# Attention front end: order of the batch-0 transpose and Q/K projection jobs, with matching placement of the layer-norm statistics steps

A Trainium2 kernel in raw Bass, reviewed for correctness before it was run.

## The reference

~~~python
import numpy as np
import jax
import jax.numpy as jnp
def _softmax(x, axis=-1):
    return jax.nn.softmax(x, axis=axis)
def _gelu(x):
    return jax.nn.gelu(x, approximate=True)
def _silu(x):
    return jax.nn.silu(x)
def _sigmoid(x):
    return jax.nn.sigmoid(x)
def _layernorm(x, axis=-1, eps=1e-05):
    m = jnp.mean(x, axis=axis, keepdims=True)
    v = jnp.var(x, axis=axis, keepdims=True)
    return (x - m) / jnp.sqrt(v + eps)
def _scatter_add(tgt, idx, src, axis=0):
    return tgt.at[idx].add(src)
def _segment_sum(src, seg, n):
    return jax.ops.segment_sum(src, seg, n)
kernel_name = 'mk_cond_seq_d1_seqx_r4_319652'
def setup_inputs(seed: int=0):
    np.random.seed(seed)
    _w = jnp.asarray
    def _rec_inputs():
        import jax
        import jax.numpy as jnp
        _rk = jax.random.key(seed)
        x = -0.0002928 + 1 * jax.random.normal(jax.random.fold_in(_rk, 1), (2, 1024, 256), jnp.float32)
        _lenS = 1024 - jax.random.randint(jax.random.fold_in(_rk, 7), (2,), 0, max(1, 1024 // 4) + 1, jnp.int32)
        _lenS2 = 1024 - jax.random.randint(jax.random.fold_in(_rk, 8), (2,), 0, max(1, 1024 // 4) + 1, jnp.int32)
        cond_1024 = 0.000887014 + 1.03683 * jax.random.normal(jax.random.fold_in(_rk, 11), (2, 256), jnp.float32)
        return (x, cond_1024)
    x, cond_1024 = _rec_inputs()
    def _L0_cond_setup():
        import math
        import jax, jax.numpy as jnp
        import numpy as np
        D_MODEL = 256
        N_HEADS = 16
        FFN_DIM = 1024
        EPS = 1e-05
        def _layernorm(x, w, b):
            mu = jnp.mean(x, axis=-1, keepdims=True)
            var = jnp.var(x, axis=-1, keepdims=True)
            return (x - mu) * jax.lax.rsqrt(var + EPS) * w + b
        def _modulate(x, shift, scale):
            return x * (1.0 + scale[:, None, :]) + shift[:, None, :]
        key = jax.random.key(seed)
        ks = jax.random.split(key, 16)
        B, S, D, F = (2, 512, D_MODEL, FFN_DIM)
        s = 0.02
        return {'x': jax.random.normal(ks[0], (B, S, D), jnp.float32), 't_emb': jax.random.normal(ks[1], (B, D), jnp.float32), 'ln1_w': jnp.ones((D,), jnp.float32), 'ln1_b': jnp.zeros((D,), jnp.float32), 'ln2_w': jnp.ones((D,), jnp.float32), 'ln2_b': jnp.zeros((D,), jnp.float32), 'wq': jax.random.normal(ks[2], (D, D), jnp.float32) * s, 'bq': jnp.zeros((D,), jnp.float32), 'wk': jax.random.normal(ks[3], (D, D), jnp.float32) * s, 'bk': jnp.zeros((D,), jnp.float32), 'wv': jax.random.normal(ks[4], (D, D), jnp.float32) * s, 'bv': jnp.zeros((D,), jnp.float32), 'wo': jax.random.normal(ks[5], (D, D), jnp.float32) * s, 'bo': jnp.zeros((D,), jnp.float32), 'wt_attn': jax.random.normal(ks[6], (D, 2 * D), jnp.float32) * s, 'bt_attn': jnp.zeros((2 * D,), jnp.float32), 'wt_ffn': jax.random.normal(ks[7], (D, 2 * D), jnp.float32) * s, 'bt_ffn': jnp.zeros((2 * D,), jnp.float32), 'w1': jax.random.normal(ks[8], (D, F), jnp.float32) * s, 'b1': jnp.zeros((F,), jnp.float32), 'w2': jax.random.normal(ks[9], (F, D), jnp.float32) * s, 'b2': jnp.zeros((D,), jnp.float32)}
    _L0_cond_all = _L0_cond_setup()
    _L0_cond_in = {k: v for k, v in _L0_cond_all.items() if k in ('ln1_w', 'ln1_b', 'ln2_w', 'ln2_b', 'wq', 'bq', 'wk', 'bk', 'wv', 'bv', 'wo', 'bo', 'wt_attn', 'bt_attn', 'wt_ffn', 'bt_ffn', 'w1', 'b1', 'w2', 'b2')}
    del _L0_cond_all
    return {'x': x, 'cond_1024': cond_1024, 'L0_cond_ln1_w': _L0_cond_in['ln1_w'], 'L0_cond_ln1_b': _L0_cond_in['ln1_b'], 'L0_cond_ln2_w': _L0_cond_in['ln2_w'], 'L0_cond_ln2_b': _L0_cond_in['ln2_b'], 'L0_cond_wq': _L0_cond_in['wq'], 'L0_cond_bq': _L0_cond_in['bq'], 'L0_cond_wk': _L0_cond_in['wk'], 'L0_cond_bk': _L0_cond_in['bk'], 'L0_cond_wv': _L0_cond_in['wv'], 'L0_cond_bv': _L0_cond_in['bv'], 'L0_cond_wo': _L0_cond_in['wo'], 'L0_cond_bo': _L0_cond_in['bo'], 'L0_cond_wt_attn': _L0_cond_in['wt_attn'], 'L0_cond_bt_attn': _L0_cond_in['bt_attn'], 'L0_cond_wt_ffn': _L0_cond_in['wt_ffn'], 'L0_cond_bt_ffn': _L0_cond_in['bt_ffn'], 'L0_cond_w1': _L0_cond_in['w1'], 'L0_cond_b1': _L0_cond_in['b1'], 'L0_cond_w2': _L0_cond_in['w2'], 'L0_cond_b2': _L0_cond_in['b2']}
def reference(x, cond_1024, L0_cond_ln1_w, L0_cond_ln1_b, L0_cond_ln2_w, L0_cond_ln2_b, L0_cond_wq, L0_cond_bq, L0_cond_wk, L0_cond_bk, L0_cond_wv, L0_cond_bv, L0_cond_wo, L0_cond_bo, L0_cond_wt_attn, L0_cond_bt_attn, L0_cond_wt_ffn, L0_cond_bt_ffn, L0_cond_w1, L0_cond_b1, L0_cond_w2, L0_cond_b2):
    import jax
    import jax.numpy as jnp
    def _L0_cond_ref(x, t_emb, ln1_w, ln1_b, ln2_w, ln2_b, wq, bq, wk, bk, wv, bv, wo, bo, wt_attn, bt_attn, wt_ffn, bt_ffn, w1, b1, w2, b2):
        import math
        import jax, jax.numpy as jnp
        import numpy as np
        D_MODEL = 256
        N_HEADS = 16
        FFN_DIM = 1024
        EPS = 1e-05
        def _layernorm(x, w, b):
            mu = jnp.mean(x, axis=-1, keepdims=True)
            var = jnp.var(x, axis=-1, keepdims=True)
            return (x - mu) * jax.lax.rsqrt(var + EPS) * w + b
        def _modulate(x, shift, scale):
            return x * (1.0 + scale[:, None, :]) + shift[:, None, :]
        B, S, D = x.shape
        H = N_HEADS
        hd = D // H
        residual = x
        xn = _layernorm(x, ln1_w, ln1_b)
        t_attn = t_emb @ wt_attn + bt_attn
        shift_a, scale_a = jnp.split(t_attn, 2, axis=-1)
        xn = _modulate(xn, shift_a, scale_a)
        q = (xn @ wq + bq).reshape(B, S, H, hd).transpose(0, 2, 1, 3)
        k = (xn @ wk + bk).reshape(B, S, H, hd).transpose(0, 2, 1, 3)
        v = (xn @ wv + bv).reshape(B, S, H, hd).transpose(0, 2, 1, 3)
        scores = jnp.einsum('bhqd,bhkd->bhqk', q, k) / math.sqrt(hd)
        attn = jax.nn.softmax(scores, axis=-1)
        out = jnp.einsum('bhqk,bhkd->bhqd', attn, v)
        out = out.transpose(0, 2, 1, 3).reshape(B, S, D)
        x = residual + (out @ wo + bo)
        residual = x
        xn = _layernorm(x, ln2_w, ln2_b)
        t_ffn = t_emb @ wt_ffn + bt_ffn
        shift_f, scale_f = jnp.split(t_ffn, 2, axis=-1)
        xn = _modulate(xn, shift_f, scale_f)
        h = jax.nn.gelu(xn @ w1 + b1, approximate=False)
        x = residual + (h @ w2 + b2)
        return x
    x = _L0_cond_ref(x, cond_1024, L0_cond_ln1_w, L0_cond_ln1_b, L0_cond_ln2_w, L0_cond_ln2_b, L0_cond_wq, L0_cond_bq, L0_cond_wk, L0_cond_bk, L0_cond_wv, L0_cond_bv, L0_cond_wo, L0_cond_bo, L0_cond_wt_attn, L0_cond_bt_attn, L0_cond_wt_ffn, L0_cond_bt_ffn, L0_cond_w1, L0_cond_b1, L0_cond_w2, L0_cond_b2)
    return x
_drawn_inputs = setup_inputs
def setup_inputs(seed=0):
    import zlib
    import numpy as np
    out = dict(_drawn_inputs(seed))
    spreads = {'L0_cond_ln1_w': (1.0, 0.6),
     'L0_cond_ln1_b': (0.0, 0.726),
     'L0_cond_ln2_w': (1.0, 0.6),
     'L0_cond_ln2_b': (0.0, 0.73),
     'L0_cond_bq': (0.0, 0.8),
     'L0_cond_bk': (0.0, 0.8),
     'L0_cond_bv': (0.0, 0.271),
     'L0_cond_bo': (0.0, 0.1),
     'L0_cond_bt_attn': (0.0, 0.748),
     'L0_cond_bt_ffn': (0.0, 0.482),
     'L0_cond_b1': (0.0, 0.1),
     'L0_cond_b2': (0.0, 0.1)}
    factors = {'L0_cond_wq': 8.0, 'L0_cond_wk': 8.0}
    for name, (base, spread) in spreads.items():
        noise = np.random.default_rng([zlib.crc32(name.encode()), seed]).standard_normal(out[name].shape)
        drawn = base * np.exp(spread * noise) if base else spread * noise
        out[name] = jnp.asarray(drawn.astype(out[name].dtype))
    for name, factor in factors.items():
        out[name] = (out[name] * factor).astype(out[name].dtype)
    return out
~~~

## The kernel before

This version passed the check below.

Parts that the change does not touch are left out, as marked.

~~~python
from contextlib import ExitStack
import concourse.bass as bass
from concourse import mybir
F32 = mybir.dt.float32
F32R = mybir.dt.float32r
BF16 = mybir.dt.bfloat16
ACT = mybir.ActivationFunctionType
ALU = mybir.AluOpType
AX_X = mybir.AxisListType.X
P = 128
EPS = 1e-5
TERMS = [(0, 0), (0, 1), (1, 0), (0, 2), (2, 0), (1, 1)]
LN_W, LN_B, BT, COND, BQ, BK, B1, B2 = (0, 12), (2, 14), (4, 16), 8, 20, 22, 24, 32
NFIRST, NCOLS = 12, 34
def layer_program(nc, x, cond, ln1_w, ln1_b, ln2_w, ln2_b, wq, bq, wk, bk, wv, bv, wo, bo,
                  wt_attn, bt_attn, wt_ffn, bt_ffn, w1, b1, w2, b2, out):
    B, S, D = x.shape
    F = w1.shape[1]
    H = 16
    HD = D // H
    DC = D // P
    FC = F // P
    NT = B * S // P
    TB = S // P
    HG = 4
    NG = B * H // HG
    VW = HD + 1
    NTERM = len(TERMS)
    KS = NTERM * HD
    SLOTS = 3
    HS = S // 512
    STEPS = HS * TB
    TG = B * S // 512
    SCALE = float(HD) ** -0.5
# ... lines 35 to 37 left out
    with ExitStack() as ctx:
        def sb(name, shape, dt):
            return ctx.enter_context(nc.sbuf_tensor(name, shape, dt))
        def sem(name):
            return ctx.enter_context(nc.semaphore(name))
# ... lines 43 to 60 left out
        bn = sb("bn", [P, NT, 6], F32)
        mean_var = sb("mean_var", [P, NT, 2], F32)
        eps_col = sb("eps_col", [P, 1], F32)
        std = sb("std", [P, NT + 1], F32)
        rstd = sb("rstd", [P, NT], F32)
        rest = sb("rest", [P, 2, 512], F32)
        row_max = sb("row_max", [P, 2, TB], F32)
        neg_max = sb("neg_max", [P, 2, 2, TB], BF16)
        neg_max_t = sb("neg_max_t", [16, HG, P], BF16)
        rsum = sb("rsum", [P, 4 * HG], F32)
        with ExitStack() as first_use:
            def sb1(name, shape, dt):
                return first_use.enter_context(nc.sbuf_tensor(name, shape, dt))
            wt_sb = sb1("wt_sb", [P, 2, DC, 2 * D], F32)
            v_all = sb1("v_all", [P, NG, TB, HG * VW], F32)
            work = sb1("work", [P, 4096], F32)
            parts = sb1("parts", [P, 2 * 3, B * DC * S], BF16)
            stack = sb1("stack", [P, SLOTS * HG * 2, S], BF16)
        w1_low = sb("w1_low", [P, DC, F], F32R)
        w2_low = sb("w2_low", [P, FC, D], F32R)
        sb("unused_of_v_all", [P, 8 * D + NG * TB * HG * VW - 2 * DC * F], F32)
        HID_RING = 4
        hid_full = sb("hid_full", [P, HID_RING, 512], F32)
        mlp_out_t = sb("mlp_out_t", [P, DC, 512], F32)
        sb("unused_of_work", [P, 4096 - (HID_RING + DC) * 512], F32)
        w1_high = sb("w1_high", [P, DC, F], F32R)
        w2_high = sb("w2_high", [P, FC, D], F32R)
        attn_t = sb("attn_t", [P, 2, DC, 512], F32)
        xhat2 = sb("xhat2", [P, 2, 4, D], F32)
        xn2_high = sb("xn2_high", [P, DC, TG * 512], F32R)
        after_slot = {name: sb(name, [P, 8 * 512], F32R) for name in
                      sorted(("hid_high", "hid_low", "xn2_low"),
                             key=lambda n: (NG - 3 + ("xn2_low", "hid_high", "hid_low").index(n)) % SLOTS)}
        hid_high = after_slot["hid_high"][:, :].rearrange("p (f t) -> p f t", f=FC)
        hid_low = after_slot["hid_low"][:, :].rearrange("p (f t) -> p f t", f=FC)
        xn2_low = after_slot["xn2_low"][:, :].rearrange("p (c t) -> p c t", c=DC)
        first_rows, other_rows = rest[0:NFIRST, 0, 0:P], rest[0:NCOLS - NFIRST, 1, 0:P]
        out_t = rest[:, 0, :]
        xn_t = work[:, :].rearrange("p (c t) -> p c t", c=DC)
        probs = work[:, :].rearrange("p (a j q) -> p a j q", a=2, j=HG)
        xhat = attn_sb[:, :, :, :, :].rearrange("p n t o f -> p (n t o f)").rearrange("p (t d) -> p t d", d=D)
        attn_out = attn_sb[:, :, :, :, :]
        psum = ctx.enter_context(nc.psum_tensor("psum", [P, 8, 512], F32))
        ST_BANK, PV_BANK, MISC_BANK = 4, 6, 7
        first_rows_in, other_rows_in = sem("first_rows_in"), sem("other_rows_in")
        wt_in = [sem("wt_attn_in"), sem("wt_ffn_in")]
        x_in = [sem(f"x_in{tg}") for tg in range(TG)]
        wqk_in, wv_in, late_in = sem("wqk_in"), sem("wv_in"), sem("late_in")
        bv_wide_made, bv_in = sem("bv_wide_made"), sem("bv_in")
        ident_made, ones_made, v_ones_made = sem("ident_made"), sem("ones_made"), sem("v_ones_made")
        cols_psum, cols_ready = sem("cols_psum"), sem("cols_ready")
        mod_psum, mod_step = sem("mod_psum"), sem("mod_step")
        stats_step, var_ready, std_ready, rstd_ready = (
            sem("stats_step"), sem("var_ready"), sem("std_ready"), sem("rstd_ready"))
        xhat_ready, xn_ready = sem("xhat_ready"), sem("xn_ready")
        a_psum = sem("a_psum")
        high_ready, rest_ready, mid_ready, parts_ready = (
            sem("high_ready"), sem("rest_ready"), sem("mid_ready"), sem("parts_ready"))
        full_ready = sem("full_ready")
        v_ready = sem("v_ready")
        stack_in = [sem(f"stack_in{j}") for j in range(HG)]
        smax_psum, smax_read, neg_ready = sem("smax_psum"), sem("smax_read"), sem("neg_ready")
        row_max_done, neg_high = sem("row_max_done"), sem("neg_high")
        misc_psum = sem("misc_psum")
        neg_t_ready = sem("neg_t_ready")
        max_row_in = [sem(f"max_row_in{j}") for j in range(HG)]
        st_psum, probs_ready = sem("st_psum"), sem("probs_ready")
        pv_step = sem("pv_step")
        v_group_ready, out_t_ready = sem("v_group_ready"), sem("out_t_ready")
        rsum_ready, attn_ready = sem("rsum_ready"), sem("attn_ready")
        bo_added, w_high_made, w_split = sem("bo_added"), sem("w_high_made"), sem("w_split")
        c_psum = sem("c_psum")
        attn_t_ready, x1_ready = sem("attn_t_ready"), sem("x1_ready")
        stats2_step, var2_ready, std2_ready, rstd2_ready = (
            sem("stats2_step"), sem("var2_ready"), sem("std2_ready"), sem("rstd2_ready"))
        xhat2_ready, xn2_full_ready, xn2_high_ready, xn2_ready = (
            sem("xhat2_ready"), sem("xn2_full_ready"), sem("xn2_high_ready"), sem("xn2_ready"))
        hid_psum, hid_full_ready, hid_high_ready, hid_ready = (
            sem("hid_psum"), sem("hid_full_ready"), sem("hid_high_ready"), sem("hid_ready"))
        mlp_out_psum, mlp_out_t_ready = sem("mlp_out_psum"), sem("mlp_out_t_ready")
        out_psum, out_ready, out_stored = sem("out_psum"), sem("out_ready"), sem("out_stored")
        a_jobs = []
        for b in range(B):
            tgs = range(b * TG // B, (b + 1) * TG // B)
            a_jobs += [("T", b, tg, c) for tg in tgs for c in range(DC)]
            for c in range(DC):
                a_jobs += [(kind, b, tg, c) for tg in tgs for kind in "QK"]
            a_jobs += [("V", b, tg, pair) for tg in tgs for pair in range(2)]
        EARLY = (HG + 1) * TB - 2
        A_RING = 3
        JOBS_BEFORE = 11
        JOB_COST = {"T": 1, "Q": 4, "K": 4, "V": 4}
        def tiles_by(i):
            def cost(jobs):
                return sum(JOB_COST[job[0]] for job in jobs[JOBS_BEFORE:])
            return EARLY * cost(a_jobs[:i]) // cost(a_jobs[:-1])
        def early_tiles(i):
            return range(tiles_by(max(i - 1, 0)), tiles_by(i))
        a_index = {job: i for i, job in enumerate(a_jobs)}
        qk_jobs = [job for job in a_jobs if job[0] in "QK"]
        def jobs(*names):
            return [(name[0], int(name[1]), c) for name in names for c in range(2)]
        A_OF_GROUP_6 = [("A", 2, 0), ("A", 3, 0)]
        c_early = {0: jobs("A0"), 1: jobs("A1"), 2: [("O", 0, 0)], 3: [("O", 0, 1)], 4: [("O", 1, 0)],
                   5: [("O", 1, 1)], 7: A_OF_GROUP_6, 9: [("T", 0, 0)], 10: [("T", 0, 1)],
                   11: [("T", 1, 0)], 12: [("T", 1, 1)]}
        DEV2_STEP = 7
        HIDDEN_STEPS = {13: 0, 14: 1}
        c_middle_a, c_middle_o, c_late = [("A", 2, 1), ("A", 3, 1)], jobs("O2", "O3"), jobs("T2", "T3")
        c_order = [job for step in c_early for job in c_early[step]] + c_middle_a + c_middle_o + c_late
        c_index = {job: i for i, job in enumerate(c_order)}
        def c_bank(kind, tg, c):
            if (kind, tg, c) in A_OF_GROUP_6:
                return tg % 2
            if tg < 2:
                return c
            return (6 if kind == "T" or tg == 3 else 4) + c
        LAST_MAX_STEP = (NG - 1) * STEPS - 4
        def st_bank(tile):
            return (4, 5, 2, 3)[tile % HG] if tile // HG > LAST_MAX_STEP else ST_BANK + tile % 2
        def a_read(i):
            kind, b, tg, c = a_jobs[i]
            if kind == "T":
                return xn_ready, DC * tg + c + 1
            if kind == "V":
                return v_ready, 2 * (2 * tg + c + 1)
            return high_ready if b else rest_ready, qk_jobs.index(a_jobs[i]) + 1
        def c_read(kind, tg, c):
            done = {"A": attn_t_ready, "O": x1_ready, "T": xn2_full_ready}[kind]
            return done, [x for x in c_order if x[0] == kind].index((kind, tg, c)) + 1
        def c_before(job):
            return [x for x in c_order[:c_order.index(job)] if c_bank(*x) == c_bank(*job)][-1:]
        def token_slice(b, c, tg):
            at = (b * DC + c) * S + (tg % (TG // B)) * 512
            return slice(at, at + 512)
        def head_in_stack(slot, j, side, first, size):
            return bass.ds(slot + ((2 * j + side) * S + first), size)
        def slot_of(group):
            return (group % SLOTS) * (HG * 2 * S)
        def misc_use(group, j):
            return j + 1 if group == 0 else HG + 6 * (group - 1) + j + 1 + (j >= 2)
        stack_flat = stack[:, :, :].rearrange("p a t -> p (a t)")
        parts_flat = parts[:, :, :]
        def load_x(engine, tg):
            tiles = slice(4 * tg, 4 * tg + 4)
            engine.dma_start(x_sb[:, tiles, :], x_tiles[:, tiles, :]).then_inc(x_in[tg], 16)
        block = ctx.enter_context(nc.Block())
        @block.sync
        def _(sp):
            def load_rows(rows, at, vec, landed):
                r = vec.rearrange("(r k) -> r k", k=P)
                sp.dma_start(rows[at:at + r.shape[0], :], r).then_inc(landed, 16)
            for at, vec in ((LN_W[0], ln1_w), (LN_B[0], ln1_b), (BT[0], bt_attn)):
                load_rows(first_rows, at, vec, first_rows_in)
            for dst, src in ((wq_sb, wq), (wk_sb, wk)):
                sp.dma_start(dst[:, :, :], src.rearrange("(c k) n -> k c n", k=P)).then_inc(wqk_in, 16)
            for at, vec in ((LN_W[1], ln2_w), (LN_B[1], ln2_b), (BT[1], bt_ffn), (BQ, bq), (BK, bk), (B1, b1), (B2, b2)):
                load_rows(other_rows, at - NFIRST, vec, other_rows_in)
            load_x(sp, 2)
            load_x(sp, 3)
            sp.dma_start(wt_sb[:, 1, :, :], wt_ffn.rearrange("(c k) n -> k c n", k=P)).then_inc(wt_in[1], 16)
            sp.dma_start(wv_sb[:, :, :], wv.rearrange("(c k) n -> k c n", k=P)).then_inc(wv_in, 16)
            sp.wait_ge(bv_wide_made, 1)
            for b in range(B):
                sp.dma_start(bv_wide[:, b, :, 0:HD], bv.rearrange("(h d) -> h d", d=HD).partition_broadcast(P)).then_inc(bv_in, 16)
            for dst, src in ((wo_sb, wo), (w1_sb, w1), (w2_sb, w2)):
                sp.dma_start(dst[:, :, :], src.rearrange("(c k) n -> k c n", k=P)).then_inc(late_in, 16)
            for dst, src in ((bo_all, bo),):
                sp.dma_start(dst[:, :], src.partition_broadcast(P)).then_inc(late_in, 16)
            def load_head(group, pair, odd, j):
                p0 = 64 * odd + 16 * j
                slot = (group % SLOTS) * (HG * 2)
                for t, (a, b) in enumerate(TERMS):
                    src = parts_flat[p0:p0 + HD, a:4 + b:3 + b - a, bass.ds(pair * S, S)]
                    at = slot + 2 * j
# ... lines 236 to 256 left out
            for j in range(HG):
                store_max(NG - 1, j)
            with sp.Fori(0, TG) as tg:
                for pair in range(2):
                    sp.wait_ge(out_ready, 2 + tg * 2 + (pair + 1))
                    sp.dma_start(out_tiles[:, bass.ds(tg * 4 + 2 * pair, 2), :],
                                 x_sb[:, bass.ds(tg * 4 + 2 * pair, 2), :]).then_inc(out_stored, 16)
            sp.wait_ge(out_stored, 16 * 2 * TG)
        @block.gpsimd
        def _(pool):
# ... lines 267 to 335 left out
        def _(pe):
# ... lines 337 to 393 left out
            pe.wait_ge(ident_made, 3)
            for i, (kind, b, tg, c) in enumerate(a_jobs):
                for tile in early_tiles(i):
                    if tile == 0:
# ... lines 398 to 426 left out
                last.then_inc(a_psum, 1)
            late_tiles = range(early_tiles(len(a_jobs) - 1).stop, (HG + 1) * TB)
            for i in range(len(a_jobs) - A_RING, len(a_jobs)):
                pe.wait_ge(*a_read(i))
            pe.wait_ge(ones_made, SLOTS)
# ... lines 432 to 564 left out
                        pe.wait_ge(w_split, 2)
                        pe.wait_ge(*c_read("T", 1, HIDDEN_STEPS[step]))
                        hidden_chunk(0, HIDDEN_STEPS[step])
            for group in range(NG):
                group_steps(group)
            hidden_chunk(0, 3)
            pe.wait_ge(attn_ready, 2 * NG)
            for job in c_middle_a + c_middle_o[:2]:
                c_job(*job)
            hidden_chunk(0, 4)
            for job in c_middle_o[2:]:
                c_job(*job)
            for f in range(5, FC):
                hidden_chunk(0, f)
            pe.wait_ge(x1_ready, 2 * 3)
            mlp_output(0, c_late)
            pe.wait_ge(xn2_ready, DC * TG)
            with pe.Fori(1, TG) as tg:
                for f in range(FC):
                    hidden_chunk(tg, f)
                    if f == 1:
                        mlp_back(tg - 1)
                pe.wait_ge(mlp_out_t_ready, tg * DC)
                mlp_output(tg)
            mlp_back(TG - 1)
        @block.scalar
        def _(act):
            load_x(act, 0)
            act.dma_start(first_rows[COND:COND + DC * B, :], cond.rearrange("b (c k) -> (b c) k", k=P)).then_inc(first_rows_in, 16)
            act.dma_start(wt_sb[:, 0, :, :], wt_attn.rearrange("(c k) n -> k c n", k=P)).then_inc(wt_in[0], 16)
            load_x(act, 1)
            def deviation(tg):
                act.wait_ge(var_ready, tg + 1)
                nc.scalar.activation(std[:, 4 * tg:4 * tg + 4], mean_var[:, 4 * tg:4 * tg + 4, 1],
                                     ACT.Sqrt, bias=eps_col[:, 0:1]).then_inc(std_ready, 1)
            def xn_out(tg, c, b):
                i = a_index[("T", b, tg, c)]
                act.wait_ge(a_psum, i + 1)
                nc.scalar.activation(xn_t[:, c, tg * 512:(tg + 1) * 512], psum[:, 4 + i % A_RING, :], ACT.Identity,
                                     bias=mod_add[:, 0, c, b:b + 1],
                                     scale=mod_mul[:, 0, c, b:b + 1]).then_inc(xn_ready, 1)
            def high_part(i):
                kind, b, tg, c = qk_jobs[i]
                at = a_index[qk_jobs[i]]
                act.wait_ge(a_psum, at + 1)
                if i == 0:
                    act.wait_ge(cols_ready, 2)
                col = (BQ if kind == "Q" else BK) + c
                if b:
                    act.wait_ge(parts_ready, i - 1)
                    nc.scalar.activation(rest[:, i % 2, :], psum[:, 4 + at % A_RING, :],
                                         ACT.Identity, bias=cols[:, col:col + 1]).then_inc(full_ready, 1)
                nc.scalar.activation(parts[:, 3 * (kind == "K"), token_slice(b, c, tg)], psum[:, 4 + at % A_RING, :],
                                     ACT.Identity, bias=cols[:, col:col + 1]).then_inc(high_ready, 1)
            def middle_part(i):
                kind, b, tg, c = qk_jobs[i]
                act.wait_ge(rest_ready, i + 1)
                nc.scalar.copy(parts[:, 3 * (kind == "K") + 1, token_slice(b, c, tg)],
                               rest[:, i % 2, :]).then_inc(mid_ready, 1)
            def v_out(b, tg, pair):
                at = a_index[("V", b, tg, pair)]
                act.wait_ge(a_psum, at + 1)
                if b == 0:
                    act.wait_ge(v_ones_made, 1)
                for t in range(2):
                    kc = (4 * tg + 2 * pair + t) % TB
                    dst = v_all[:, b * HG:(b + 1) * HG, kc, :].rearrange("p g (j w) -> p g j w", j=HG)
                    nc.scalar.copy(
                        dst[:, :, :, 0:HD],
                        psum[:, 4 + at % A_RING, t * D:(t + 1) * D].rearrange("p (g j d) -> p g j d", g=HG, j=HG)
                    ).then_inc(v_ready, 1)
            def turned_max(group, j):
                act.wait_ge(misc_psum, misc_use(group, j))
                if group:
                    act.wait_ge(max_row_in[j], 32 * group)
                nc.scalar.copy(neg_max_t[:, j, :], psum[0:16, MISC_BANK, 0:64].bitcast(BF16)).then_inc(neg_t_ready, 1)
            def first_turned(tile):
                if tile % TB == 3 and tile > TB:
                    turned_max(0, tile // TB - 1)
            deviation(0)
            deviation(1)
            act.wait_ge(mod_step, 5)
            for i, (kind, b, tg, c) in enumerate(a_jobs):
                for tile in early_tiles(i):
                    first_turned(tile)
                if kind == "T":
                    xn_out(tg, c, b)
                    if i == 3:
                        deviation(2)
                        deviation(3)
                if kind in "QK":
                    n = qk_jobs.index(a_jobs[i])
                    high_part(n)
                    if n % (len(qk_jobs) // B):
                        middle_part(n - 1)
                if kind == "V" and tg % (TG // B) == 0 and c == 0:
                    middle_part((b + 1) * len(qk_jobs) // B - 1)
                    if b:
                        nc.scalar.activation(std[:, NT:NT + 1], eps_col[:, 0:1], ACT.Exp)
                if kind == "V":
                    v_out(b, tg, c)
            for tile in range(early_tiles(len(a_jobs) - 1).stop, (HG + 1) * TB):
                first_turned(tile)
            def exponentials(tile):
                act.wait_ge(st_psum, tile + 1)
                nc.scalar.activation(probs[:, tile // HG % 2, tile % HG, :], psum[:, st_bank(tile), :], ACT.Exp,
                                     scale=SCALE).then_inc(probs_ready, 1)
            act.wait_ge(a_psum, len(a_jobs))
            def deviation2(b):
                act.wait_ge(var2_ready, 2 * b + 2)
                nc.scalar.activation(std[:, b * TB:(b + 1) * TB], mean_var[:, b * TB:(b + 1) * TB, 1],
                                     ACT.Sqrt, bias=eps_col[:, 0:1]).then_inc(std2_ready, 1)
            for j in range(HG):
                exponentials(j)
            for group in range(NG):
                more = group + 1 < NG
                for step in range(STEPS):
                    for j in range(HG):
                        if step + 1 < STEPS or more:
                            if j == 0 and (group or step):
                                act.wait_ge(pv_step, group * STEPS + step)
                            exponentials((group * STEPS + step + 1) * HG + j)
                        if j == 1 and step % 4 == 1 and more:
                            turned_max(group + 1, step // 4)
                        if j == 1 and step == DEV2_STEP and not more:
                            deviation2(0)
                        if step % TB == TB - 1 and j == 1:
                            half = step // TB
                            act.wait_ge(pv_step, group * STEPS + step + 1)
                            if group or half:
                                act.wait_ge(attn_ready, group * 2 + half)
                            nc.scalar.copy(out_t, psum[:, PV_BANK, :]).then_inc(out_t_ready, 1)
            def c_job(kind, tg, c):
                act.wait_ge(c_psum, c_index[kind, tg, c] + 1)
                src = psum[:, c_bank(kind, tg, c), :]
                if kind == "A":
                    nc.scalar.copy(attn_t[:, tg % 2, c, :], src).then_inc(attn_t_ready, 1)
                else:
                    act.wait_ge(xn2_ready, DC * tg + c - 1)
                    b = tg * B // TG
                    nc.scalar.activation(rest[:, c, :], src, ACT.Identity,
                                         bias=mod_add[:, 1, c, b:b + 1],
                                         scale=mod_mul[:, 1, c, b:b + 1]).then_inc(xn2_full_ready, 1)
            def hidden(tg, first=False, chunks=range(FC)):
                for f in chunks:
                    act.wait_ge(hid_psum, tg * FC + (f + 1))
                    if f >= HID_RING or not first:
                        act.wait_ge(hid_ready, tg * FC + (f + 1 - HID_RING))
                    nc.scalar.activation(hid_full[:, f % HID_RING, :], psum[:, f % 4, :], ACT.Gelu,
                                         bias=cols[:, B1 + f:B1 + f + 1]).then_inc(hid_full_ready, 1)
            def output(tg, first=False):
                for c in range(DC):
                    act.wait_ge(mlp_out_psum, tg * DC + (c + 1))
                    if c == 0 and not first:
                        act.wait_ge(out_psum, tg * 2)
                    nc.scalar.activation(mlp_out_t[:, c, :], psum[:, 4 + c, :], ACT.Identity,
                                         bias=cols[:, B2 + c:B2 + c + 1]).then_inc(mlp_out_t_ready, 1)
            hidden(0, True, range(0, 2))
            for job in c_middle_a:
                c_job(*job)
            hidden(0, True, range(2, 4))
            deviation2(1)
            hidden(0, True, range(4, FC))
            for job in c_late:
                c_job(*job)
            output(0, first=True)
            with act.Fori(1, TG) as tg:
                hidden(tg)
                output(tg)
        @block.vector
        def _(dve):
            nc.vector.memset(eps_col[:, :], EPS).then_inc(stats_step, 1)
            nc.vector.memset(rsum[:, :], 0.0).then_inc(out_ready, 2)
            def stats(tg):
                dve.wait_ge(x_in[tg], 16)
                for t in range(4 * tg, 4 * tg + 4):
                    nc.vector.bn_stats(bn[:, t, :], x_sb[:, t, :]).then_inc(stats_step, 1)
                dve.wait_ge(stats_step, 1 + 4 * (tg + 1))
                for t in range(4 * tg, 4 * tg + 4):
                    last = nc.vector.bn_aggr(mean_var[:, t, :], bn[:, t, :])
                last.then_inc(var_ready, 1)
            def normalise(tg):
                dve.wait_ge(std_ready, tg + 1)
                tiles = slice(4 * tg, 4 * tg + 4)
                nc.vector.reciprocal(rstd[:, tiles], std[:, tiles]).then_inc(rstd_ready, 1)
                dve.wait_ge(rstd_ready, tg + 1)
                for t in range(4 * tg, 4 * tg + 4):
                    nc.vector.tensor_scalar(xhat[:, t, :], x_sb[:, t, :], mean_var[:, t, 0:1],
                                            rstd[:, t:t + 1], ALU.subtract, ALU.mult).then_inc(xhat_ready, 1)
            t_mod_v = t_mod[:, :, :].rearrange("p (l s c) b -> p l s c b", l=2, s=2)
            def modulation(l):
                done = 5 * l
                dve.wait_ge(mod_psum, l + 1)
                dve.wait_ge(cols_ready, l + 1)
                nc.vector.tensor_tensor(t_mod[:, 4 * l:4 * l + 4, :],
                                        psum[:, 1 + l, 0:4 * B].rearrange("p (f b) -> p f b", b=B),
                                        cols[:, BT[l]:BT[l] + 4].unsqueeze(2).broadcast_to([P, 4, B]),
                                        ALU.add).then_inc(mod_step, 1)
                dve.wait_ge(mod_step, done + 1)
                nc.vector.tensor_scalar(mod_one[:, l, :, :], t_mod_v[:, l, 1, :, :], 1.0, None,
                                        ALU.add).then_inc(mod_step, 1)
                dve.wait_ge(mod_step, done + 2)
                for dst, at in ((mod_mul, LN_W[l]), (mod_add, LN_B[l])):
                    nc.vector.tensor_tensor(dst[:, l, :, :], mod_one[:, l, :, :],
                                            cols[:, at:at + DC].unsqueeze(2).broadcast_to([P, DC, B]),
                                            ALU.mult).then_inc(mod_step, 1)
                dve.wait_ge(mod_step, done + 4)
                nc.vector.tensor_tensor(mod_add[:, l, :, :], mod_add[:, l, :, :], t_mod_v[:, l, 0, :, :],
                                        ALU.add).then_inc(mod_step, 1)
            def columns(first, last, bank, n):
                dve.wait_ge(cols_psum, n)
                nc.vector.tensor_copy(cols[:, first:last], psum[:, bank, 0:last - first]).then_inc(cols_ready, 1)
            columns(0, NFIRST, 0, 1)
            stats(0)
            normalise(0)
            modulation(0)
            stats(1)
            normalise(1)
            columns(NFIRST, NCOLS, 3, 2)
            stats(2)
            stats(3)
            normalise(2)
            normalise(3)
            def rest_part(i):
                kind, b, tg, c = qk_jobs[i]
                at = a_index[qk_jobs[i]]
                dve.wait_ge(high_ready, i + 1)
                if i >= 2:
                    dve.wait_ge(parts_ready, i - 1)
                col = (BQ if kind == "Q" else BK) + c
                nc.vector.scalar_tensor_tensor(
                    out=rest[:, i % 2, :], in0=psum[:, 4 + at % A_RING, :], scalar=cols[:, col:col + 1],
                    in1=parts[:, 3 * (kind == "K"), token_slice(b, c, tg)],
                    op0=ALU.add, op1=ALU.subtract).then_inc(rest_ready, 1)
            def tile_max(tile, j, qc):
                dve.wait_ge(smax_psum, tile + 1)
                at = 2 * (qc % 2)
                nc.vector.reduce_max(row_max[:, j % 2, qc:qc + 1],
                                     psum[:, at:at + 2, :].rearrange("p a q -> p (a q)"), AX_X).then_inc(smax_read, 1)
            def negate(head, j):
                dve.wait_ge(smax_read, (head + 1) * TB)
                nc.vector.tensor_scalar(neg_max[:, j % 2, 0, :], row_max[:, j % 2, :], -1.0, None,
                                        ALU.mult).then_inc(neg_high, 1)
                dve.wait_ge(neg_high, head + 1)
                nc.vector.scalar_tensor_tensor(out=neg_max[:, j % 2, 1, :], in0=row_max[:, j % 2, :], scalar=-1.0,
                                               in1=neg_max[:, j % 2, 0, :], op0=ALU.mult,
                                               op1=ALU.subtract).then_inc(neg_ready, 1)
            def first_maxima(tile):
                head, qc = divmod(tile, TB)
                tile_max(tile, head % HG, qc)
                if qc == TB - 1:
                    negate(head, head % HG)
            for i, (kind, b, tg, c) in enumerate(a_jobs):
                for tile in early_tiles(i):
                    if tile == 0:
                        modulation(1)
                    first_maxima(tile)
                if kind in "QK" and b == 0:
                    rest_part(qk_jobs.index(a_jobs[i]))
            for tile in range(early_tiles(len(a_jobs) - 1).stop, (HG + 1) * TB):
                first_maxima(tile)
            def residual(tg):
                for pair in range(2):
                    dve.wait_ge(c_psum, c_index["O", tg, pair] + 1)
                    t = 4 * tg + 2 * pair
                    dve.wait_ge(bo_added, t + 2)
                    nc.vector.tensor_tensor(x_sb[:, t:t + 2, :], psum[:, c_bank("O", tg, pair), :].rearrange("p (t d) -> p t d", d=D),
                                            x_sb[:, t:t + 2, :], ALU.add).then_inc(x1_ready, 1)
                dve.wait_ge(x1_ready, 2 * tg + 2)
                for t in range(4 * tg, 4 * tg + 4):
                    nc.vector.bn_stats(bn[:, t, :], x_sb[:, t, :]).then_inc(stats2_step, 1)
                dve.wait_ge(stats2_step, 4 * tg + 4)
                for t in range(4 * tg, 4 * tg + 4):
                    last = nc.vector.bn_aggr(mean_var[:, t, :], bn[:, t, :])
                last.then_inc(var2_ready, 1)
            def normalise2(b):
                dve.wait_ge(std2_ready, b + 1)
                nc.vector.reciprocal(rstd[:, b * TB:(b + 1) * TB], std[:, b * TB:(b + 1) * TB]).then_inc(rstd2_ready, 1)
                dve.wait_ge(rstd2_ready, b + 1)
                for tg in range(2 * b, 2 * b + 2):
                    if tg >= 2:
                        dve.wait_ge(c_psum, c_index["T", tg - 2, DC - 1] + 1)
                    for t in range(4):
                        at = 4 * tg + t
                        nc.vector.tensor_scalar(xhat2[:, tg % 2, t, :], x_sb[:, at, :], mean_var[:, at, 0:1],
                                                rstd[:, at:at + 1], ALU.subtract, ALU.mult).then_inc(xhat2_ready, 1)
            def split_xn2(tg, c, buffer):
                n, tokens = DC * tg + c, slice(tg * 512, (tg + 1) * 512)
                dve.wait_ge(xn2_full_ready, n + 1)
                nc.vector.tensor_copy(xn2_high[:, c, tokens], rest[:, buffer, :]).then_inc(xn2_high_ready, 1)
                dve.wait_ge(xn2_high_ready, n + 1)
                nc.vector.tensor_tensor(xn2_low[:, c, tokens], rest[:, buffer, :], xn2_high[:, c, tokens],
                                        ALU.subtract).then_inc(xn2_ready, 1)
            def early_c_job(kind, tg, c):
                if kind == "O":
                    if c == 1:
                        residual(tg)
                    if c == 1 and tg == 1:
                        normalise2(0)
                    return
                dve.wait_ge(c_psum, c_index[kind, tg, c] + 1)
                src = psum[:, c_bank(kind, tg, c), :]
                if kind == "A":
                    nc.vector.tensor_copy(attn_t[:, tg % 2, c, :], src).then_inc(attn_t_ready, 1)
# ... lines 869 to 920 left out
            for kind, tg, c in c_late:
                split_xn2(tg, c, c)
            with dve.Fori(1, TG) as tg:
                split_hidden(tg, last_output=True)
            add_output(TG - 1)
_INS = ["x", "cond_1024"] + ["L0_cond_" + n for n in (
    "ln1_w", "ln1_b", "ln2_w", "ln2_b", "wq", "bq", "wk", "bk", "wv", "bv", "wo", "bo",
    "wt_attn", "bt_attn", "wt_ffn", "bt_ffn", "w1", "b1", "w2", "b2")]
def kernel(**inputs):
# ... lines 930 to 934 left out
    for name in _INS:
        a = np.ascontiguousarray(inputs[name])
        arrays["in_" + name] = a
        args.append(nc.dram_tensor("in_" + name, a.shape, mybir.dt.from_np(a.dtype), kind="ExternalInput").ap())
    args.append(nc.dram_tensor("out_dram", arrays["in_x"].shape, F32, kind="ExternalOutput").ap())
# ... lines 940 to 943 left out
~~~

## The change

The first Q and K projections need only the first 512 tokens, so they are issued as soon as those tokens are transposed, before the transposes of the second 512. This fills the tensor engine while the second token group is still being normalised. ScalarE's square roots for token groups 2 and 3 stay tied to the last batch-0 transpose job, now named by its coordinates rather than its index. VectorE takes the statistics of token group 1 before the modulation arithmetic, so that ScalarE can have the second standard deviation sooner.

~~~diff
--- before.py
+++ after.py
@@ -144,8 +144,10 @@
             tgs = range(b * TG // B, (b + 1) * TG // B)
             a_jobs += [("T", b, tg, c) for tg in tgs for c in range(DC)]
             for c in range(DC):
                 a_jobs += [(kind, b, tg, c) for tg in tgs for kind in "QK"]
+            if b == 0:
+                a_jobs[DC:DC + 4] = a_jobs[2 * DC:2 * DC + 2] + a_jobs[DC:2 * DC]
             a_jobs += [("V", b, tg, pair) for tg in tgs for pair in range(2)]
         EARLY = (HG + 1) * TB - 2
         A_RING = 3
         JOBS_BEFORE = 11
@@ -648,9 +650,9 @@
                 for tile in early_tiles(i):
                     first_turned(tile)
                 if kind == "T":
                     xn_out(tg, c, b)
-                    if i == 3:
+                    if (b, tg, c) == (0, TG // B - 1, DC - 1):
                         deviation(2)
                         deviation(3)
                 if kind in "QK":
                     n = qk_jobs.index(a_jobs[i])
@@ -776,10 +778,10 @@
                 nc.vector.tensor_copy(cols[:, first:last], psum[:, bank, 0:last - first]).then_inc(cols_ready, 1)
             columns(0, NFIRST, 0, 1)
             stats(0)
             normalise(0)
+            stats(1)
             modulation(0)
-            stats(1)
             normalise(1)
             columns(NFIRST, NCOLS, 3, 2)
             stats(2)
             stats(3)
~~~

## The check

The check is the build for the chip, then a run in the instruction-level simulator with its race detector on. The run must end, and the outputs must be finite and agree with the reference within bounds. The ways it can end:

A. it passes
B. a data race: two accesses to the same memory (SBUF, PSUM or DRAM) that nothing orders, a PSUM bank conflict among them
C. a semaphore race: a wait that different increments can meet, or an increment or clear that is not ordered with a wait and can change what the wait sees
D. deadlock or hang: instructions wait on each other for ever, whether the build finds the cycle, the simulator stops, or the run times out
E. NaN or inf turns up in an output or on the way
F. wrong values: finite, but they differ from the reference by more than the check allows
G. a read of memory that was never written or still holds another tile's data, or an access out of bounds
H. the build refuses the kernel: no space, an operand or instruction that the hardware rules do not allow, or a check of the builder such as low-precision accumulation
I. the chip stops the program with an error

## The review, before the run

**New job order.** With DC = 2, the slice assignment is `a_jobs[2:6] = a_jobs[4:6] + a_jobs[2:4]`. Batch 0 becomes:
- 0 T(0,0), 1 T(0,1), 2 Q(0,0), 3 K(0,0)
- 4 T(1,0), 5 T(1,1), 6 Q(1,0), 7 K(1,0)
- then the c = 1 projections at 8–11 and V at 12–15

No job is lost or doubled. The relative order inside `qk_jobs` and among the T jobs is unchanged, so the thresholds in `a_read` for `xn_ready`, `rest_ready` and `v_ready` still match the order of increments.

**Early tiles.** `JOBS_BEFORE` is 11, so the permuted jobs cost nothing in `tiles_by`. The `early_tiles` schedule is the same as before. Safe.

**VectorE prologue.** Moving `stats(1)` before `modulation(0)` is safe. `stats(1)` needs only `x_in[1]` and its own `stats_step` counts. ScalarE runs `deviation(1)` before its wait on `mod_step` 5. The `mod_step` and `cols_ready` counts do not move.

**`rest` aliasing.** `first_rows` and `other_rows` live in `rest`. VectorE passes both `columns` calls, and so both `cols_psum` waits, before any `rest_part`. Safe.

**PE reads of `xn_t`.** Q at index 2 now comes before any ring wait, and Q(1,0) at index 6 follows a ring slot last used by K rather than T. These jobs need explicit `xn_ready` waits in the PE lines not shown. If those were missing there would be a race. This is a secondary doubt.

**ScalarE against VectorE: the least trusted place.** ScalarE's stream in the loop is now:
1. `xn_out` for jobs 0 and 1.
2. Job 2: `high_part(0)`. It waits for `cols_ready` 2, which VectorE gives after `normalise(1)`. `deviation(1)` has already run, so this is reachable.
3. Job 3: n = 1, so `high_part(1)`. Then `if n % (len(qk_jobs) // B)` is 1 % 8, which is true, so `middle_part(0)` runs. It executes `act.wait_ge(rest_ready, i + 1)`, that is `rest_ready` ≥ 1.
4. Jobs 4 and 5: `xn_out`. Only after job 5, under `(b, tg, c) == (0, TG // B - 1, DC - 1)`, come `deviation(2)` and `deviation(3)`.

VectorE's stream is `columns(NFIRST, NCOLS, 3, 2)`, `stats(2)`, `stats(3)`, `normalise(2)`, `normalise(3)`, then the job loop holding `rest_part(0)`. `normalise(2)` executes `dve.wait_ge(std_ready, tg + 1)`, that is `std_ready` ≥ 3. The third increment comes from `deviation(2)`.

The cycle is closed:
- ScalarE stops in `middle_part(0)` for `rest_ready` 1.
- That increment is `rest_part(0)`, which sits behind `normalise(2)` on VectorE.
- `normalise(2)` waits for `std_ready` 3, which is `deviation(2)`, behind `middle_part(0)` on ScalarE.

Both streams run in order, so neither moves. GpSimd cannot supply the missing increment: batch-0 residuals are made by VectorE under `b == 0`, and the batch-1 path starts from `full_ready`, which ScalarE signals much later.

A second cycle lies beside it if PE waits `a_read(i - A_RING)` before reusing a bank. T(1,1) is job 5 and reuses bank 6 from job 2, whose reader is `rest_ready` ≥ 1. So job 5 could not be issued, and the `xn_out` in front of `deviation(2)` could not run either.

In the old order all four batch-0 T jobs and both deviations preceded `high_part(0)`. VectorE therefore got past `normalise(3)` before any wait on `rest_ready`. The change removes that property without moving `normalise(2)` and `normalise(3)` behind the first `rest_part` calls, or the two deviations ahead of the projections.

**Numerics, shapes, space.** The arithmetic, shapes and allocations do not change.

Chances: A 3%, B 4%, C 1%, D 89%, E 0.5%, F 1%, G 1%, H 0.5%, I 0%.

Forecast: D

## The result

The version deadlocked.

~~~text
DeadlockException: Deadlock detected!
simulate(): machine quiescent with 37 timeline(s) still parked — deadlock:
  core 0 I-3980: parked on SemWait { wait: SyncWait { sync_type: semaphore, id: 128, ant_name: Some("rest_ready"), wait_mode: sem_ge_imm, wait_value: Some(1), wait_reg: None }, receive_overhead_ns: 8 }
  core 0 I-3982: parked on DeviceAcquire { device: Engine { engine: Activation, component: WAIT_STAGE }, role: OTHER, parts: DeviceParts { mask: 65535, mode: 0 } }
  core 0 I-3984: parked on DeviceAcquire { device: Engine { engine: Activation, component: WAIT_STAGE }, role: OTHER, parts: DeviceParts { mask: 65535, mode: 0 } }
  core 0 I-3986: parked on DeviceAcquire { device: Engine { engine: Activation, component: WAIT_STAGE }, role: OTHER, parts: DeviceParts { mask: 65535, mode: 0 } }
  core 0 I-3988: parked on DeviceAcquire { device: Engine { engine: Activation, component: WAIT_STAGE }, role: OTHER, parts: DeviceParts { mask: 65535, mode: 0 } }
  core 0 I-3990: parked on DeviceAcquire { device: Engine { engine: Activation, component: WAIT_STAGE }, role: OTHER, parts: DeviceParts { mask: 65535, mode: 0 } }
  core 0 I-3992: parked on DeviceAcquire { device: Engine { engine: Activation, component: WAIT_STAGE }, role: OTHER, parts: DeviceParts { mask: 65535, mode: 0 } }
  core 0 I-3994: parked on DeviceAcquire { device: Engine { engine: Activation, component: WAIT_STAGE }, role: OTHER, parts: DeviceParts { mask: 65535, mode: 0 } }
  core 0 I-3996: parked on DeviceAcquire { device: Engine { engine: Activation, component: WAIT_STAGE }, role: OTHER, parts: DeviceParts { mask: 65535, mode: 0 } }
  core 0 I-4004: parked on DeviceAcquire { device: Engine { engine: Activation, component: ISSUE_QUEUE }, role: OTHER, parts: DeviceParts { mask: 65535, mode: 0 } }
  core 0 I-459: parked on SemWait { wait: SyncWait { sync_type: semaphore, id: 129, ant_name: Some("mid_ready"), wait_mode: sem_ge_imm, wait_value: Some(1), wait_reg: None }, receive_overhead_ns: 35 }
  core 0 I-461: parked on DeviceAcquire { device: Engine { engine: Pool, component: WAIT_STAGE }, role: OTHER, parts: DeviceParts { mask: 65535, mode: 0 } }
  core 0 I-463: parked on DeviceAcquire { device: Engine { engine: Pool, component: WAIT_STAGE }, role: OTHER, parts: DeviceParts { mask: 65535, mode: 0 } }
  core 0 I-465: parked on DeviceAcquire { device: Engine { engine: Pool, component: WAIT_STAGE }, role: OTHER, parts: DeviceParts { mask: 65535, mode: 0 } }
  core 0 I-467: parked on DeviceAcquire { de
~~~

## The repair

A later version passed the same check. Against the failing version:

~~~diff
--- before.py
+++ after.py
@@ -645,26 +645,25 @@
                     turned_max(0, tile // TB - 1)
             deviation(0)
             deviation(1)
             act.wait_ge(mod_step, 5)
             for i, (kind, b, tg, c) in enumerate(a_jobs):
                 for tile in early_tiles(i):
                     first_turned(tile)
                 if kind == "T":
                     xn_out(tg, c, b)
-                    if (b, tg, c) == (0, TG // B - 1, DC - 1):
-                        deviation(2)
-                        deviation(3)
                 if kind in "QK":
                     n = qk_jobs.index(a_jobs[i])
                     high_part(n)
                     if n % (len(qk_jobs) // B):
                         middle_part(n - 1)
+                    if n in (2, 3):
+                        deviation(n)
                 if kind == "V" and tg % (TG // B) == 0 and c == 0:
                     middle_part((b + 1) * len(qk_jobs) // B - 1)
                     if b:
                         nc.scalar.activation(std[:, NT:NT + 1], eps_col[:, 0:1], ACT.Exp)
                 if kind == "V":
                     v_out(b, tg, c)
             for tile in range(early_tiles(len(a_jobs) - 1).stop, (HG + 1) * TB):
                 first_turned(tile)
             def exponentials(tile):
@@ -777,22 +776,18 @@
                 dve.wait_ge(cols_psum, n)
                 nc.vector.tensor_copy(cols[:, first:last], psum[:, bank, 0:last - first]).then_inc(cols_ready, 1)
             columns(0, NFIRST, 0, 1)
             stats(0)
             normalise(0)
             stats(1)
             modulation(0)
             normalise(1)
             columns(NFIRST, NCOLS, 3, 2)
-            stats(2)
-            stats(3)
-            normalise(2)
-            normalise(3)
             def rest_part(i):
                 kind, b, tg, c = qk_jobs[i]
                 at = a_index[qk_jobs[i]]
                 dve.wait_ge(high_ready, i + 1)
                 if i >= 2:
                     dve.wait_ge(parts_ready, i - 1)
                 col = (BQ if kind == "Q" else BK) + c
                 nc.vector.scalar_tensor_tensor(
                     out=rest[:, i % 2, :], in0=psum[:, 4 + at % A_RING, :], scalar=cols[:, col:col + 1],
@@ -816,19 +811,24 @@
                 tile_max(tile, head % HG, qc)
                 if qc == TB - 1:
                     negate(head, head % HG)
             for i, (kind, b, tg, c) in enumerate(a_jobs):
                 for tile in early_tiles(i):
                     if tile == 0:
                         modulation(1)
                     first_maxima(tile)
                 if kind in "QK" and b == 0:
-                    rest_part(qk_jobs.index(a_jobs[i]))
+                    n = qk_jobs.index(a_jobs[i])
+                    rest_part(n)
+                    if n in (1, 2):
+                        stats(n + 1)
+                    if n in (3, 4):
+                        normalise(n - 1)
             for tile in range(early_tiles(len(a_jobs) - 1).stop, (HG + 1) * TB):
                 first_maxima(tile)
             def residual(tg):
                 for pair in range(2):
                     dve.wait_ge(c_psum, c_index["O", tg, pair] + 1)
                     t = 4 * tg + 2 * pair
                     dve.wait_ge(bo_added, t + 2)
                     nc.vector.tensor_tensor(x_sb[:, t:t + 2, :], psum[:, c_bank("O", tg, pair), :].rearrange("p (t d) -> p t d", d=D),
                                             x_sb[:, t:t + 2, :], ALU.add).then_inc(x1_ready, 1)
~~~

## Which parts matter

Each of these was run through the same check:

- only the part of the repair at lines 654 to 656 (from `if (b, tg, c) == (0, TG // B - 1, DC - 1):`) of the failing version: deadlocked, as before
- only the part of the repair at lines 662 to 662 (from `if kind == "V" and tg % (TG // B) == 0 and c == 0:`) of the failing version: deadlocked, as before
- only the part of the repair at lines 786 to 789 (from `stats(2)`) of the failing version: deadlocked, as before
- only the part of the repair at lines 825 to 825 (from `rest_part(qk_jobs.index(a_jobs[i]))`) of the failing version: deadlocked, as before
- the repair without its part at lines 654 to 656 (from `if (b, tg, c) == (0, TG // B - 1, DC - 1):`) of the failing version: deadlocked, as before
- the repair without its part at lines 662 to 662 (from `if kind == "V" and tg % (TG // B) == 0 and c == 0:`) of the failing version: deadlocked, as before

## Why

**The lines.** The cause is the new job order together with two pieces of code that did not move with it:
- `a_jobs[DC:DC + 4] = a_jobs[2 * DC:2 * DC + 2] + a_jobs[DC:2 * DC]` puts Q(0,0) and K(0,0) at indices 2 and 3, ahead of T(1,0) and T(1,1) at 4 and 5.
- `if (b, tg, c) == (0, TG // B - 1, DC - 1):` keeps `deviation(2)` and `deviation(3)` behind job 5 on ScalarE.
- `normalise(2)` and `normalise(3)` still precede the VectorE loop that calls `rest_part`.

**Order on each engine.** ScalarE handles jobs 0 and 1, then `high_part(0)` at job 2, then `high_part(1)` and `middle_part(0)` at job 3. `deviation(2)` comes only after job 5.

VectorE runs `columns(NFIRST, NCOLS, 3, 2)`, `stats(2)`, `stats(3)`, `normalise(2)`, `normalise(3)`, and only then `rest_part(0)`.

**The cycle.** `middle_part(0)` waits for `rest_ready` 1, which `rest_part(0)` gives. On VectorE that call stands behind `normalise(2)`, which waits for `std_ready` 3. The third increment comes from `deviation(2)`, which on ScalarE stands behind `middle_part(0)`.

**The message.** The first row is parked on `rest_ready` with value 1, and the rows after it are queued on the Activation wait stage and, in one row, on its issue queue. In ScalarE's code only `middle_part` waits on that semaphore, and the value 1 means `i` = 0. The next semaphore row waits for `mid_ready` 1, which `middle_part(0)` would have given. Pool rows queue behind it.

**The repair.** It moves work on both engines and weakens no wait, so it cures the cycle.
- VectorE now runs `rest_part(0)`, `rest_part(1)`, `stats(2)`, `rest_part(2)`, `stats(3)`, `rest_part(3)`, `normalise(2)`, `rest_part(4)`, `normalise(3)`. `rest_ready` 1 no longer depends on `std_ready` 3.
- ScalarE runs each deviation after `high_part(n)` and `middle_part(n - 1)` for n = 2 and 3. By then `stats(n)` depends only on its `x_in` load, `rest_part(n - 1)` and what precedes it.

**What the runs of parts show.** Every single part alone still deadlocks.
- Lines 654 to 656, 662 or 825 alone leave `normalise(2)` ahead of `rest_part(0)`.
- Lines 786 to 789 alone remove `stats(2)`, so by the code `deviation(2)` waits for a `var_ready` 3 that nothing gives.
- The repair without lines 654 to 656 has, by the code, another cycle. `deviation(3)` after job 5 waits for `var_ready` 4 from `stats(3)`. That stands behind `rest_part(2)`, which waits for `high_ready` 3 from `high_part(2)` at job 6, behind `deviation(3)`.
- The repair without line 662 has no third `std_ready` increment at all.

The repair without lines 786 to 789, and without line 825, was not run. By the code the first keeps the original cycle and the second leaves `var_ready` 3 unmade.

**What has nothing to do with it.** The repair keeps the new job order and the swap of `stats(1)` with `modulation(0)`, and it passes. Neither is wrong in itself.

A smaller repair may exist: run `deviation(2)` and `deviation(3)` on ScalarE before `middle_part(0)`, since `stats(2)` and `stats(3)` need nothing from it. Not run.

**Not settled.** The message is cut off before any VectorE or PE row, so VectorE's stop at `std_ready` 3 is read from the code. Whether PE was also held at job 5 by the ring wait cannot be seen. "Deadlocked, as before" does not say where each partial version stopped.

## On a chip

It would hang on a chip too: each engine executes its own stream, and neither of the two semaphore waits can be met, so the run would end in a timeout. This rests on the code and on the Trainium skill's page "Debugging Trainium Hangs", which names an unsatisfiable set of semaphore waits as a cause of kernel hangs.

## The review in hindsight

The review was right in letter and cause. The deciding step was writing the two in-order streams side by side after the permutation: `middle_part(0)` at job 3 before `deviation(2)` after job 5, and `normalise(2)` before `rest_part(0)`. The tool's first row, `rest_ready` with value 1, is the wait it named, and the Pool row on `mid_ready` 1 fits a `middle_part(0)` that never ran.

The second cycle, through PE's bank ring at job 5, was stated with an "if". The truncated message neither confirms nor refutes it.

The secondary doubt about `xn_ready` waits on PE is closed by the repair. It keeps the new job order, does not touch PE, and passes with the race detector on.

The closing remark offered two remedies as alternatives: moving the normalisations behind the first `rest_part` calls, or moving the deviations ahead of the projections. The actual repair did the first and also put the deviations later. In that arrangement leaving the deviations after job 5 still deadlocked, because `stats(3)` had gone behind `rest_part(2)`.

## What to carry to other kernels

When a shared job list drives several engines, reordering it can move a wait on one engine ahead of work that another engine's code before the loop still needs. Write out each engine's stream in its new order, and for each wait find what stands ahead of its producer. A step that used to finish before a cross-engine handshake in the loop may now stand behind it. When one side of a handshake is moved, recheck the other: here three of the repair's four parts were not enough, as the run of the repair without lines 654 to 656 shows.
